# A change to a kernel

A Trainium2 kernel in Tile for eight cores. Each change is traced through the code before it is run; then its result is given, and at the end why.

## The inputs

From the reference program:

~~~python
kernel_name = 'mk_seq_postln_d1_jaxref_r2_eba977'
~~~

The reference program's inputs, by name, type and shape, before any split over the cores:

~~~text
L0_attn_query: bfloat16 [16, 1024, 512]
L0_attn_key_param: bfloat16 [1, 32, 512]
L0_attn_Wq: bfloat16 [512, 512]
L0_attn_bq: bfloat16 [512]
L0_attn_Wk: bfloat16 [512, 512]
L0_attn_bk: bfloat16 [512]
L0_attn_Wv: bfloat16 [512, 512]
L0_attn_bv: bfloat16 [512]
L0_attn_Wo: bfloat16 [512, 512]
L0_attn_bo: bfloat16 [512]
L0_ffn_Win: bfloat16 [512, 64]
L0_ffn_bin_: bfloat16 [64]
L0_ffn_W1: bfloat16 [64, 16]
L0_ffn_b1: bfloat16 [64, 16]
L0_ffn_W2: bfloat16 [64, 16]
L0_ffn_b2: bfloat16 [64]
L0_ffn_Wout: bfloat16 [64, 512]
L0_ffn_bout: bfloat16 [512]
~~~

## The kernel

This version passes the check below.

~~~python
from contextlib import ExitStack
import numpy as np
from concourse import mybir
from concourse.masks import make_identity
from concourse.replica_groups import get_cc_xor_peer_info
BF = mybir.dt.bfloat16
F32 = mybir.dt.float32
I32 = mybir.dt.int32
ALU = mybir.AluOpType
ACTF = mybir.ActivationFunctionType
AX = mybir.AxisListType
ET = mybir.EngineType
R = 8
G = 2
NT = 16
EPS = 1e-5
SCALE = 1.0 / np.sqrt(32.0)
def input_shard_spec():
    return {"L0_attn_query": (("core_a", "core_b", "hbm"), None, None)}
def kernel(tc, ins, outs):
    nc = tc.nc
    x = ins["L0_attn_query"].rearrange("b t d -> (b t) d")
    out = outs[0].rearrange("b t d -> (b t) d")
    GRP = [list(range(8))]
    W = lambda n: (ins[n][:, :] if len(ins[n].shape) == 2 else ins[n][:] if len(ins[n].shape) == 1 else ins[n])
    es = ExitStack()
    cp = es.enter_context(tc.sbuf_pool(name="const", bufs=1))
    dsts = [cp.tile([128, 7, G, 512], BF, name=f"d{r}") for r in range(R)]
    xs = cp.tile([128, NT, 512], BF, name="xs")
    xT = cp.tile([128, 4, 2048], BF, name="xT")
    ident = cp.tile([128, 128], BF, name="ident")
    make_identity(nc, ident[:])
    ones_bf = cp.tile([128, 128], BF, name="ones_bf")
    nc.vector.memset(ones_bf[:], 1.0)
    Wqk = cp.tile([128, 4, 512], BF, name="Wqk")
    crow = cp.tile([1, 512], BF, name="crow")
    Vbd = cp.tile([128, 16, 128], BF, name="Vbd")
    wo = cp.tile([128, 4, 512], BF, name="wo")
    W2c = cp.tile([128, 4, 66], BF, name="W2c")
    boW = cp.tile([1, 66], BF, name="boW")
    boB = cp.tile([128, 512], BF, name="boB")
    WinX = cp.tile([128, 4, 66], BF, name="WinX")
    Dm = cp.tile([128, 9, 65], BF, name="Dm")
    Tc = cp.tile([128, 8, 128], BF, name="Tc")
    Wx = cp.tile([65, 512], BF, name="Wx")
    binc = cp.tile([128, 1], F32, name="binc")
    cst = cp.tile([65, 1], F32, name="cst")
    epsc = cp.tile([128, 1], F32, name="epsc")
    nc.vector.memset(epsc[:], EPS)
    mask = cp.tile([128, 16, 8], F32, name="mask")
    nc.gpsimd.memset(mask[:], 1.0)
    nc.gpsimd.memset(mask[:, :, 0:1], 0.0)
    invk = cp.tile([128, 16, 8], F32, name="invk")
    for j in range(8):
        nc.gpsimd.memset(invk[:, :, j:j + 1], 1.0 / (j + 1))
    wp = es.enter_context(tc.sbuf_pool(name="work", bufs=2))
    pz = es.enter_context(tc.psum_pool(name="pz", bufs=2))
    pt = es.enter_context(tc.psum_pool(name="pt", bufs=2))
    py = es.enter_context(tc.psum_pool(name="py", bufs=3))
    pmx = es.enter_context(tc.psum_pool(name="pmx", bufs=1))
    pm_ = pt
    MX = {}
    def mx(n):
        if n not in MX:
            MX[n] = pmx.tile([128, 512], F32, name="mx", tag="mx")
        return MX[n]
    S = nc.scalar
    V = nc.vector
    T = nc.tensor
    P = nc.gpsimd
    fl = lambda t: t[:].rearrange("p a b -> p (a b)")
    scr = [dsts[r][:].rearrange("p a b c -> p (a b c)") for r in range(R)]
    def big(r, i, n=512):
        return scr[r][:, i * 512:i * 512 + 4 * n].rearrange("p (k n) -> p k n", k=4)
    wk, wq, wv = big(7, 0), big(7, 4), big(7, 8)
    wqT, woT = big(6, 0), big(6, 4)
    win = scr[6][:, 8 * 512:8 * 512 + 256].rearrange("p (k n) -> p k n", k=4)
    KTb = scr[6][:, 9 * 512:10 * 512].rearrange("p (k n) -> p k n", k=4)
    KT = scr[6][:, 10 * 512:11 * 512].rearrange("p (k j n) -> p k j n", k=4, j=4)
    woutb = scr[5][0:64, 0:512]
    kp = scr[5][0:32, 512:1024]
    brow = scr[5][0:16, 1024:1152]
    borow = scr[5][0:1, 1536:2048]
    bvrow = scr[5][0:1, 2048:2560]
    boutr = scr[5][0:1, 2560:3072]
    on512 = scr[5][:, 3072:3200]
    w1b, b1b, w2b = (scr[5][:, 3200 + 8 * i:3208 + 8 * i] for i in range(3))
    binb = scr[5][:, 3232:3233]
    b2b = scr[5][0:64, 3234:3235]
    S.activation(out=epsc[:, :], in_=epsc[:, :], func=ACTF.Sqrt)
    V.memset(epsc[:], EPS)
    nc.sync.dma_start(out=kp, in_=W("L0_attn_key_param")[0, :, :])
    nc.sync.dma_start(out=wk, in_=W("L0_attn_Wk").rearrange("(k p) n -> p k n", p=128))
    for i, n in enumerate(["bq", "bk", "bv", "bo"]):
        S.dma_start(out=brow[4 * i:4 * i + 4, :], in_=W(f"L0_attn_{n}").rearrange("(k p) -> k p", p=128))
    S.dma_start(out=borow, in_=W("L0_attn_bo").rearrange("(o n) -> o n", o=1))
    S.dma_start(out=bvrow, in_=W("L0_attn_bv").rearrange("(o n) -> o n", o=1))
    nc.sync.dma_start(out=wq, in_=W("L0_attn_Wq").rearrange("(k p) n -> p k n", p=128))
    for hg in range(4):
        for b in range(2):
            o = b * 1024 + hg * 256
            nc.sync.dma_start(out=xs[64 * b:64 * b + 64, 4 * hg:4 * hg + 4, :], in_=x[o:o + 256, :].rearrange("(h p) d -> p h d", p=64))
    nc.sync.dma_start(out=wv, in_=W("L0_attn_Wv").rearrange("(k p) n -> p k n", p=128))
    nc.sync.dma_start(out=wo[:], in_=W("L0_attn_Wo").rearrange("(k p) n -> p k n", p=128))
    nc.sync.dma_start(out=win, in_=W("L0_ffn_Win").rearrange("(k p) n -> p k n", p=128))
    nc.sync.dma_start(out=woutb, in_=W("L0_ffn_Wout"))
    nc.sync.dma_start(out=boutr, in_=W("L0_ffn_bout").rearrange("(o n) -> o n", o=1))
    for hf in range(2):
        ps = slice(64 * hf, 64 * hf + 64)
        hs = slice(8 * hf, 8 * hf + 8)
        nc.sync.dma_start(out=w1b[ps, :], in_=W("L0_ffn_W1")[:, hs])
        nc.sync.dma_start(out=b1b[ps, :], in_=W("L0_ffn_b1")[:, hs])
        nc.sync.dma_start(out=w2b[ps, :], in_=W("L0_ffn_W2")[:, hs])
        nc.sync.dma_start(out=binb[ps, :], in_=W("L0_ffn_bin_").rearrange("(p o) -> p o", o=1))
    nc.sync.dma_start(out=b2b, in_=W("L0_ffn_b2").rearrange("(p o) -> p o", o=1))
    def pT(shape, dt=F32, name="pp"):
        return pm_.tile(shape, dt, name=name, tag="t")
    bcol = cp.tile([128, 4, 4], F32, name="bcol")
    bqb = cp.tile([128, 4], BF, name="bqb")
    kpT = cp.tile([128, 4, 32], BF, name="kpT")
    ktf = cp.tile([128, 4, 32], F32, name="ktf")
    V.memset(KTb, 0.0)
    P.memset(Vbd[:], 0.0)
    pk = pT([128, 4, 32], BF)
    for c in range(4):
        T.transpose(out=pk[:, c, :], in_=kp[:, c * 128:(c + 1) * 128], identity=ident[0:32, 0:32])
    V.tensor_copy(out=kpT[:], in_=pk[:])
    pb = pT([128, 16], BF)
    T.transpose(out=pb[:], in_=brow, identity=ident[0:16, 0:16])
    V.tensor_copy(out=fl(bcol), in_=pb[:])
    V.tensor_copy(out=bqb[:], in_=bcol[:, 0, :])
    pkt = pT([128, 4, 32])
    for k in range(4):
        for c in range(4):
            T.matmul(out=pkt[:, k, :], lhsT=wk[:, c, k * 128:(k + 1) * 128], rhs=kpT[:, c, :], start=(c == 0), stop=(c == 3))
    V.tensor_tensor(out=ktf[:], in0=pkt[:], in1=bcol[:, 1, :].unsqueeze(2).to_broadcast([128, 4, 32]), op=ALU.add)
    for h in range(4):
        q = slice(32 * h, 32 * h + 32)
        V.tensor_scalar(out=KTb[q, :, q], in0=ktf[q, :, :], scalar1=float(SCALE), scalar2=None, op0=ALU.mult)
    for k in range(4):
        pw = pt.tile([128, 512], BF, name="pw", tag="t")
        for c in range(4):
            T.transpose(out=pw[:, c * 128:(c + 1) * 128], in_=wq[:, c, k * 128:(k + 1) * 128], identity=ident[:])
        S.copy(out=wqT[:, k, :], in_=pw[:])
    for c in range(4):
        pq = pT([128, 512])
        for k in range(4):
            T.matmul(out=pq[:, k * 128:(k + 1) * 128], lhsT=wqT[:, k, c * 128:(c + 1) * 128], rhs=KTb[:, k, :], start=True, stop=True)
        S.copy(out=Wqk[:, c, :], in_=pq[:])
    pc = pT([1, 512])
    for k in range(4):
        T.matmul(out=pc[:, k * 128:(k + 1) * 128], lhsT=bqb[:, k:k + 1], rhs=KTb[:, k, :], start=True, stop=True)
    S.copy(out=crow[:], in_=pc[:])
    pbb = pT([128, 512])
    T.matmul(out=pbb[:], lhsT=ones_bf[0:1, :], rhs=borow, start=True, stop=True)
    S.copy(out=boB[:], in_=pbb[:])
    for h in range(NT):
        ptx = (pt.tile([128, 4, 128], BF, name="ptx", tag="t") if h % 2 else py.tile([128, 4, 128], BF, name="ptx2", tag="yp"))
        for c in range(4):
            T.transpose(out=ptx[:, c, :], in_=xs[:, h, c * 128:(c + 1) * 128], identity=ident[:])
        (S.copy if h % 3 == 2 else V.tensor_copy)(out=xT[:, :, h * 128:(h + 1) * 128], in_=ptx[:])
    def xbias(lo, hi):
        for h in range(lo, hi):
            P.tensor_tensor(out=xs[:, h, :], in0=xs[:, h, :], in1=boB[:], op=ALU.add)
    xbias(0, 6)
    def prep_v():
        for j in range(4):
            S.copy(out=KT[:, :, j, :], in_=ktf[:])
        pv = pT([128, 16, 32])
        for c in range(4):
            T.matmul(out=fl(pv), lhsT=KT[:, c, :, :].rearrange("p a b -> p (a b)"), rhs=wv[:, c, :], start=(c == 0), stop=False)
        T.matmul(out=fl(pv), lhsT=ones_bf[0:1, :], rhs=bvrow, start=False, stop=True)
        for j in range(4):
            q = slice(32 * j, 32 * j + 32)
            S.copy(out=Vbd[q, :, q], in_=pv[q, :, :])
    def prep_wo():
        for c in range(4):
            pw = pt.tile([128, 512], BF, name="pw", tag="t")
            for k in range(4):
                T.transpose(out=pw[:, k * 128:(k + 1) * 128], in_=wo[:, k, c * 128:(c + 1) * 128], identity=ident[:])
            S.copy(out=woT[:, c, :], in_=pw[:])
    def prep_win():
        V.memset(on512, 1.0 / 512)
        pm = pT([128, 64])
        for c in range(4):
            T.matmul(out=pm[:], lhsT=on512, rhs=win[:, c, :], start=(c == 0), stop=(c == 3))
        V.memset(WinX[:, :, 64:65], 1.0)
        V.memset(WinX[:, :, 65:66], 0.0)
        V.tensor_tensor(out=WinX[:, :, 0:64], in0=win, in1=pm[:].unsqueeze(1).to_broadcast([128, 4, 64]), op=ALU.subtract)
        p2 = pT([128, 4, 65])
        for k in range(4):
            for c in range(4):
                T.matmul(out=p2[:, k, :], lhsT=woT[:, c, k * 128:(k + 1) * 128], rhs=WinX[:, c, 0:65], start=(c == 0), stop=(c == 3))
        S.copy(out=W2c[:, :, 0:65], in_=p2[:])
        V.tensor_tensor(out=W2c[:, :, 65:66], in0=p2[:, :, 64:65], in1=W2c[:, :, 64:65], op=ALU.subtract)
        bob = cp.tile([128, 4], BF, name="bob")
        V.tensor_copy(out=bob[:], in_=bcol[:, 3, :])
        p3 = pT([1, 66])
        for c in range(4):
            T.matmul(out=p3[:], lhsT=bob[:, c:c + 1], rhs=WinX[:, c, :], start=(c == 0), stop=(c == 3))
        V.tensor_copy(out=boW[:], in_=p3[:])
        V.tensor_tensor(out=boW[:, 65:66], in0=p3[:, 64:65], in1=boW[:, 64:65], op=ALU.subtract)
    f8 = lambda name, n=8: cp.tile([128, n], F32, name=name)
    w1f, b1f, w2f, pos, sgn, aw, ws, th, ln, cw = (f8(n) for n in ("w1f", "b1f", "w2f", "pos", "sgn", "aw", "ws", "th", "ln", "cw"))
    aw2 = f8("aw2", 9)
    c0 = f8("c0", 1)
    id2 = cp.tile([128, 65], BF, name="id2")
    chl = cp.tile([128, 2], BF, name="chl")
    def prep_f1():
        P.tensor_copy(out=w1f[:], in_=w1b)
        P.tensor_copy(out=b1f[:], in_=b1b)
        P.tensor_copy(out=w2f[:], in_=w2b)
        P.tensor_copy(out=binc[:], in_=binb)
        P.tensor_scalar(out=pos[:], in0=w1f[:], scalar1=0.0, scalar2=None, op0=ALU.is_ge)
        P.tensor_scalar(out=sgn[:], in0=pos[:], scalar1=2.0, scalar2=-1.0, op0=ALU.mult, op1=ALU.add)
        P.tensor_tensor(out=aw[:], in0=w1f[:], in1=sgn[:], op=ALU.mult)
        P.tensor_scalar(out=aw[:], in0=aw[:], scalar1=1e-6, scalar2=None, op0=ALU.max)
        P.tensor_tensor(out=ws[:], in0=aw[:], in1=sgn[:], op=ALU.mult)
        P.tensor_tensor(out=aw2[:, 0:8], in0=aw[:], in1=w2f[:], op=ALU.mult)
        P.tensor_scalar(out=ln[:], in0=pos[:], scalar1=-1.0, scalar2=None, op0=ALU.add)
        P.tensor_tensor(out=ln[:], in0=ln[:], in1=aw2[:, 0:8], op=ALU.mult)
        P.tensor_tensor(out=cw[:], in0=w2f[:], in1=b1f[:], op=ALU.mult)
        P.tensor_tensor(out=cw[:], in0=cw[:], in1=pos[:], op=ALU.mult)
        P.memset(id2[:, 64:65], 0.0)
        P.tensor_tensor(out=id2[:, 0:64], in0=ident[:, 0:64], in1=ident[:, 64:128], op=ALU.add)
    def prep_f2():
        V.reciprocal(out=ws[:], in_=ws[:])
        V.tensor_reduce(out=aw2[:, 8:9], in_=ln[:], axis=AX.X, op=ALU.add)
        V.tensor_reduce(out=c0[:], in_=cw[:], axis=AX.X, op=ALU.add)
        V.scalar_tensor_tensor(out=th[:], in0=b1f[:], scalar=-1.0, in1=ws[:], op0=ALU.mult, op1=ALU.mult)
        S.copy(out=Tc[:], in_=th[:].unsqueeze(2).to_broadcast([128, 8, 128]))
        for h in range(9):
            P.tensor_scalar(out=Dm[:, h, :], in0=id2[:], scalar1=aw2[:, h:h + 1], scalar2=None, op0=ALU.mult)
        V.tensor_copy(out=chl[:, 0:1], in_=c0[:])
        V.tensor_tensor(out=chl[:, 1:2], in0=c0[:], in1=chl[:, 0:1], op=ALU.subtract)
        pcs = pT([64, 2])
        T.matmul(out=pcs[:], lhsT=id2[:, 0:64], rhs=chl[:], start=True, stop=True)
        V.memset(cst[64:65, :], 1.0)
        V.tensor_tensor(out=cst[0:64, :], in0=pcs[:, 0:1], in1=b2b, op=ALU.add)
        V.tensor_tensor(out=cst[0:64, :], in0=cst[0:64, :], in1=pcs[:, 1:2], op=ALU.add)
    def prep_f3():
        wsum = cp.tile([64, 1], F32, name="wsum")
        bsum = cp.tile([1, 1], F32, name="bsum")
        junkw = wp.tile([128, 512], BF, name="junk", bufs=1)
        S.activation(out=junkw[0:64, :], in_=woutb, func=ACTF.Copy, scale=-1.0 / 512, accum_out=wsum[:])
        S.activation(out=Wx[0:64, :], in_=woutb, func=ACTF.Identity, bias=wsum[:])
        S.activation(out=junkw[0:1, :], in_=boutr, func=ACTF.Copy, scale=-1.0 / 512, accum_out=bsum[:])
        S.activation(out=Wx[64:65, :], in_=boutr, func=ACTF.Identity, bias=bsum[:])
    def newton(d):
        rl = wp.tile([128, 16, 32], F32, name="rl", bufs=1)
        ri = wp.tile([128, 16, 32], F32, name="ri", bufs=1)
        Sm = wp.tile([128, 16], F32, name="nS", bufs=1)
        C = wp.tile([128, 16], F32, name="nC", bufs=1)
        V.tensor_scalar(out=ri[:], in0=d[:], scalar1=0.0, scalar2=None, op0=ALU.is_gt)
        V.tensor_scalar(out=rl[:], in0=d[:], scalar1=0.0, scalar2=None, op0=ALU.max)
        V.tensor_reduce(out=C[:], in_=ri[:], axis=AX.X, op=ALU.add)
        V.tensor_reduce(out=Sm[:], in_=rl[:], axis=AX.X, op=ALU.add)
        V.reciprocal(out=C[:], in_=C[:])
        V.scalar_tensor_tensor(out=Sm[:], in0=Sm[:], scalar=-1.0, in1=C[:], op0=ALU.add, op1=ALU.mult)
        V.tensor_tensor(out=d[:], in0=d[:], in1=Sm[:].unsqueeze(2).to_broadcast([128, 16, 32]), op=ALU.subtract)
    fz = cp.tile([128, 32], F32, name="fz")
    V.memset(fz[:], 0.0)
    LIM = 16.001
    xTj = xT[:].rearrange("p c (n j) -> p c j n", j=16)
    U = [dict() for _ in range(NT)]
    H = [dict() for _ in range(NT)]
    ATs = {}
    def pe_z(n):
        k, jg = n // 4, n % 4
        zp = U[n]["z"] = pz.tile([128, 16, 32], F32, name="zp", tag="z")
        T.matmul(out=zp[:].rearrange("p (j h) s -> p j (h s)", j=4), lhsT=ones_bf[0:1, :], rhs=crow[:, k * 128:(k + 1) * 128].unsqueeze(1).to_broadcast([1, 4, 128]), start=True, stop=False)
        for j in range(4):
            for c in range(4):
                T.matmul(out=zp[:, 4 * j:4 * j + 4, :].rearrange("p a b -> p (a b)"), lhsT=xTj[:, c, 4 * jg + j, :], rhs=Wqk[:, c, k * 128:(k + 1) * 128], start=False, stop=(j == 3 and c == 3))
    def dve_max(n, lo, hi):
        if lo == 0:
            U[n]["t8"] = wp.tile([128, 16, 8], F32, name="t8")
        for h in range(lo, hi):
            V.max(out=U[n]["t8"][:, h, :], in_=U[n]["z"][:, h, :])
    def dve_tau(n, i):
        if i == 0:
            U[n]["cum"] = wp.tile([128, 16, 8], F32, name="cum")
        cum = U[n]["cum"]
        if i == 0:
            V.tensor_tensor_scan(out=fl(cum), data0=fl(mask), data1=fl(U[n]["t8"]), initial=0.0, op0=ALU.mult, op1=ALU.add)
        elif i == 1:
            V.scalar_tensor_tensor(out=fl(cum), in0=fl(cum), scalar=-1.0, in1=fl(invk), op0=ALU.add, op1=ALU.mult)
        else:
            tau = U[n]["tau"] = wp.tile([128, 16], F32, name="tau")
            V.tensor_reduce(out=tau[:], in_=cum[:], axis=AX.X, op=ALU.max)
    def dve_d(n):
        d = U[n]["d"] = wp.tile([128, 16, 32], F32, name="d", bufs=4)
        V.tensor_tensor(out=d[:].rearrange("p (h j) s -> p j h s", h=4), in0=U[n]["z"][:].rearrange("p (j h) s -> p j h s", j=4), in1=U[n]["tau"][:].rearrange("p (j h) -> p j h", j=4).unsqueeze(3).to_broadcast([128, 4, 4, 32]), op=ALU.subtract)
    def act_relu(n):
        A = U[n]["A"] = wp.tile([128, 4, 4, 32], BF, name="A", bufs=4)
        U[n]["Av"] = A[:].rearrange("p h j s -> p (h j s)")
        U[n]["dv"] = fl(U[n]["d"])
        U[n]["T"] = wp.tile([128, 1], F32, name="T", bufs=4)
        S.activation(out=U[n]["Av"], in_=U[n]["dv"], func=ACTF.Relu, accum_out=U[n]["T"][:])
    def dve_bad(n):
        bad = U[n]["bad"] = wp.tile([128, 2], BF, name="bad")
        for i, k in enumerate((n - 1, n - 2)):
            if 0 <= k < NT:
                V.tensor_scalar(out=bad[:, i:i + 1], in0=U[k]["T"][:], scalar1=LIM, scalar2=(256.0 if i else 1.0), op0=ALU.is_gt, op1=ALU.mult)
    def pe_flag(n):
        U[n]["pf"] = mx(n)[0:1, 0:1]
        ks = [i for i, k in enumerate((n - 1, n - 2)) if 0 <= k < NT]
        for i in ks:
            T.matmul(out=U[n]["pf"], lhsT=ones_bf[:, 0:1], rhs=U[n]["bad"][:, i:i + 1], start=(i == ks[0]), stop=(i == ks[-1]))
    def act_fi(n):
        U[n]["fi"] = wp.tile([1, 1], I32, name="fi")
        S.copy(out=U[n]["fi"][:], in_=U[n]["pf"])
    def finish(d, Av, dv):
        for _ in range(2):
            newton(d)
        V.tensor_scalar(out=Av, in0=dv, scalar1=0.0, scalar2=0.0, op0=ALU.max, op1=ALU.add, accum_out=fz[:, 0:1])
        fy = wp.tile([128, 32], F32, name="fy", bufs=1)
        V.transpose(out=fy[:], in_=fz[:])
        fm = wp.tile([128, 1], F32, name="fm", bufs=1)
        V.tensor_reduce(out=fm[:], in_=fy[:], axis=AX.X, op=ALU.max)
        fq = wp.tile([1, 4], F32, name="fq", bufs=1)
        for b in range(4):
            V.tensor_copy(out=fq[:, b:b + 1], in_=fm[32 * b:32 * b + 1, :])
        f1 = wp.tile([1, 1], F32, name="f1", bufs=1)
        V.tensor_reduce(out=f1[:], in_=fq[:], axis=AX.X, op=ALU.max)
        fi2 = wp.tile([1, 1], I32, name="fi2", bufs=1)
        V.tensor_scalar(out=fi2[:], in0=f1[:], scalar1=LIM, scalar2=None, op0=ALU.is_gt)
        rv2 = V.value_load(fi2[0:1, 0:1], min_val=0, max_val=1)
        with tc.If(rv2 > 0, preferred_fallthrough_block=False):
            for _ in range(20):
                newton(d)
            V.tensor_scalar(out=Av, in0=dv, scalar1=0.0, scalar2=None, op0=ALU.max)
    def dve_if(n):
        rv = V.value_load(U[n]["fi"][0:1, 0:1], min_val=0, max_val=128 * 257)
        with tc.If(rv > 0):
            k = n - 1
            if k < NT:
                newton(U[k]["d"])
                V.tensor_scalar(out=U[k]["Av"], in0=U[k]["dv"], scalar1=0.0, scalar2=0.0, op0=ALU.max, op1=ALU.add, accum_out=U[k]["T"][:])
            k = n - 2
            if k >= 0:
                with tc.If(rv > 255, preferred_fallthrough_block=False):
                    finish(U[k]["d"], U[k]["Av"], U[k]["dv"])
    def pe_AT(n):
        k, jg = n // 4, n % 4
        pta = U[n]["pta"] = pt.tile([128, 4, 128], BF, name="pta", tag="t")
        for h in range(4):
            T.transpose(out=pta[:, h, :], in_=U[n]["A"][:, h, :, :].rearrange("p j s -> p (j s)"), identity=ident[:])
    def act_AT(n):
        k, jg = n // 4, n % 4
        if jg == 0:
            ATs[k] = wp.tile([128, 4, 4, 128], BF, name="AT")
        S.copy(out=ATs[k][:, :, jg, :], in_=U[n]["pta"][:])
    def pe_OT(h):
        po = H[h]["po"] = pt.tile([128, 512], F32, name="po", tag="t")
        for jg in range(4):
            T.matmul(out=po[:, jg * 128:(jg + 1) * 128], lhsT=Vbd[:, h, :], rhs=ATs[h // 4][:, h % 4, jg, :].rearrange("p (n b l) -> p b n l", b=2, l=4), start=True, stop=True)
    def act_OT(h):
        OT = H[h]["OT"] = wp.tile([128, 4, 128], BF, name="OT")
        (V.tensor_copy if h >= 12 else S.copy)(out=fl(OT), in_=H[h]["po"][:])
    def pe_s(h):
        OT = H[h]["OT"]
        o = 4 + 66 * (h % 2)
        ps = H[h]["ps"] = mx(SL)[:, o:o + 66]
        for c in range(4):
            T.matmul(out=ps, lhsT=xT[:, c, h * 128:(h + 1) * 128], rhs=WinX[:, c, :], start=(c == 0), stop=False)
        for c in range(4):
            T.matmul(out=ps, lhsT=OT[:, c, :], rhs=W2c[:, c, :], start=False, stop=False)
        T.matmul(out=ps, lhsT=ones_bf[0:1, :], rhs=boW[:], start=False, stop=True)
    def pe_y(h):
        OT = H[h]["OT"]
        yp = H[h]["yp"] = (pz.tile([128, 512], F32, name="yz", tag="z") if h in (13, 15) else py.tile([128, 512], F32, name="yp", tag="yp"))
        T.matmul(out=yp[:], lhsT=ident[:], rhs=xs[:, h, :], start=True, stop=False)
        for c in range(4):
            T.matmul(out=yp[:], lhsT=OT[:, c, :], rhs=wo[:, c, :], start=False, stop=(c == 3))
    def dve_nm(h):
        H[h]["nm"] = wp.tile([128, 1], F32, name="nm", bufs=6)
        sj = wp.tile([128, 2], F32, name="sj")
        V.tensor_scalar(out=sj[:], in0=H[h]["ps"][:, 64:66], scalar1=-1.0 / 512, scalar2=0.0, op0=ALU.mult, op1=ALU.add, accum_out=H[h]["nm"][:])
        H[h]["sr"] = wp.tile([128, 64], F32, name="sr", bufs=4)
        V.tensor_copy(out=H[h]["sr"][:], in_=H[h]["ps"][:, 0:64])
    def act_sq1(h):
        H[h]["q1"] = wp.tile([128, 1], F32, name="q1", bufs=4)
        junk = wp.tile([128, 512], BF, name="junk", bufs=1)
        S.activation(out=junk[:], in_=H[h]["yp"][:], func=ACTF.Square, bias=H[h]["nm"][:], accum_out=H[h]["q1"][:])
    def act_sqrt1(h):
        H[h]["stdc"] = wp.tile([128, 65], BF, name="stdc", bufs=4)
        S.activation(out=H[h]["stdc"][:], in_=H[h]["q1"][:].to_broadcast([128, 65]), func=ACTF.Sqrt, scale=1.0 / 512, bias=epsc[:])
    def dve_r1(h):
        H[h]["r1"] = wp.tile([128, 1], F32, name="r1", bufs=4)
        V.reciprocal(out=H[h]["r1"][:], in_=H[h]["stdc"][:, 0:1])
        H[h]["e2"] = wp.tile([128, 1], F32, name="e2", bufs=5)
        V.tensor_scalar(out=H[h]["e2"][:], in0=H[h]["q1"][:], scalar1=EPS / 512, scalar2=EPS * EPS, op0=ALU.mult, op1=ALU.add)
    def act_sn(h):
        sn = H[h]["sn"] = wp.tile([128, 2, 64], BF, name="sn")
        sb = H[h]["sr"][:].unsqueeze(1).to_broadcast([128, 2, 64])
        if h >= 12:
            V.tensor_scalar(out=sn[:], in0=sb, scalar1=H[h]["r1"][:], scalar2=None, op0=ALU.mult)
        else:
            S.activation(out=sn[:], in_=sb, func=ACTF.Copy, scale=H[h]["r1"][:])
    def pe_sT(h):
        H[h]["pst"] = pm_.tile([128, 2, 128], BF, name="pst", tag="t")
        T.transpose(out=H[h]["pst"][:, 0, :], in_=H[h]["sn"][:].rearrange("p a b -> p (a b)"), identity=ident[:])
        T.transpose(out=H[h]["pst"][0:65, 1, :], in_=H[h]["stdc"][:], identity=ident[:])
    def act_sT(h):
        H[h]["sT"] = wp.tile([128, 128], BF, name="sT")
        if h >= 12:
            V.tensor_scalar(out=H[h]["sT"][:], in0=H[h]["pst"][:, 0, :], scalar1=binc[:], scalar2=None, op0=ALU.add)
        else:
            S.activation(out=H[h]["sT"][:], in_=H[h]["pst"][:, 0, :], func=ACTF.Identity, bias=binc[:])
        H[h]["stdB"] = wp.tile([65, 128], BF, name="stdB", bufs=3)
        S.copy(out=H[h]["stdB"][:], in_=H[h]["pst"][0:65, 1, :])
    def dve_u(h):
        u = H[h]["u"] = wp.tile([128, 8, 128], BF, name="u", bufs=1)
        V.tensor_tensor(out=u[:], in0=H[h]["sT"][:].unsqueeze(1).to_broadcast([128, 8, 128]), in1=Tc[:], op=ALU.max)
    def pe_g(h):
        o = 140 + 128 * (h % 2)
        pg = H[h]["pg"] = mx(SL)[0:65, o:o + 128]
        T.matmul(out=pg, lhsT=Dm[:, 8, :], rhs=H[h]["sT"][:], start=True, stop=False)
        for i in range(8):
            T.matmul(out=pg, lhsT=Dm[:, i, :], rhs=H[h]["u"][:, i, :], start=False, stop=(i == 7))
    def dve_g(h):
        gT = H[h]["gT"] = wp.tile([65, 128], BF, name="gT")
        V.scalar_tensor_tensor(out=gT[:], in0=H[h]["pg"], scalar=cst[:], in1=H[h]["stdB"][:], op0=ALU.add, op1=ALU.mult)
    def pe_f(h):
        T.matmul(out=H[h]["yp"][:], lhsT=H[h]["gT"][:], rhs=Wx[:], start=False, stop=True, skip_group_check=True)
    def act_sq2(h):
        H[h]["q2"] = wp.tile([128, 1], F32, name="q2", bufs=4)
        junk = wp.tile([128, 512], BF, name="junk", bufs=1)
        S.activation(out=junk[:], in_=H[h]["yp"][:], func=ACTF.Square, bias=H[h]["nm"][:], accum_out=H[h]["q2"][:])
        S.activation(out=H[h]["q2"][:], in_=H[h]["q2"][:], func=ACTF.Sqrt, scale=1.0 / 512, bias=H[h]["e2"][:])
    def dve_r2(h):
        H[h]["r2"] = wp.tile([128, 1], F32, name="r2")
        V.reciprocal(out=H[h]["r2"][:], in_=H[h]["q2"][:])
        H[h]["nr"] = wp.tile([128, 1], F32, name="nr")
        V.tensor_tensor(out=H[h]["nr"][:], in0=H[h]["nm"][:], in1=H[h]["r2"][:], op=ALU.mult)
    def act_out(h):
        if h % 2 and h >= 12:
            V.tensor_scalar(out=xs[:, h, :], in0=H[h]["yp"][:], scalar1=H[h]["r2"][:], scalar2=H[h]["nr"][:], op0=ALU.mult, op1=ALU.add)
        else:
            S.activation(out=xs[:, h, :], in_=H[h]["yp"][:], func=ACTF.Identity, scale=H[h]["r2"][:], bias=H[h]["nr"][:])
    def on(f, i, *a):
        if 0 <= i < NT:
            f(i, *a)
    HS = {n: [n - 6] for n in range(6, 18)}
    HS[18] = [12, 13]
    HS[19] = [14, 15]
    U += [dict(), dict()]
    def every(f, hs):
        for h in hs:
            f(h)
    def upto(f, i, hi, *a):
        if 1 <= i < hi:
            f(i, *a)
    with tc.manual_schedule(engines={ET.PE, ET.Activation, ET.DVE}):
        pe_z(0)
        for n in range(23):
            SL = n
            ha, hb, hc, hd = (HS.get(n - i, []) for i in range(4))
            every(pe_g, hc)
            every(pe_OT, ha)
            on(act_relu, n - 1)
            every(act_sqrt1, hb)
            every(act_OT, ha)
            on(dve_max, n, 0, 3)
            every(dve_r2, hd)
            upto(dve_bad, n, NT + 2)
            upto(pe_flag, n, NT + 2)
            every(act_out, hd)
            on(dve_max, n, 3, 16)
            every(dve_r1, hb)
            every(dve_g, hc)
            upto(act_fi, n, NT + 2)
            every(act_sn, hb)
            on(pe_z, n + 1)
            every(pe_sT, hb)
            every(act_sT, hb)
            on(dve_tau, n, 0)
            every(pe_f, hc)
            every(act_sq2, hc)
            every(pe_s, ha)
            every(pe_y, ha)
            on(dve_tau, n, 1)
            every(dve_nm, ha)
            on(dve_tau, n, 2)
            every(act_sq1, ha)
            on(dve_d, n)
            upto(dve_if, n, NT + 2)
            every(dve_u, hb)
            on(pe_AT, n - 2)
            on(act_AT, n - 2)
            if n == 0:
                prep_f1()
                prep_v()
            elif n == 1:
                prep_wo()
            elif n == 2:
                prep_win()
            elif n == 3:
                prep_f2()
                xbias(6, NT)
            elif n == 4:
                prep_f3()
    with tc.collective(replica_groups=GRP, sems=R, shared_outs=[d[:] for d in dsts]) as cc:
        for arm in tc.SwitchCoreId([ET.Pool], n=128):
            rank = arm.logical % 8
            for r in range(R):
                if rank == 0:
                    tot = 0
                    for s in range(1, 8):
                        tot += bin(get_cc_xor_peer_info(arm.logical + s, s, node_id_4=arm.node_id_4).peer_dma_mask).count("1")
                    cc.wait_entry_barrier(synchronizes=[])
                    cc.wait_inc(cc.sems[r], tot, acquire=[dsts[r][:]])
                else:
                    p = get_cc_xor_peer_info(arm.logical, rank, node_id_4=arm.node_id_4)
                    cc.remote_dma(dsts[r][:, rank - 1, :, :], xs[:, 2 * r:2 * r + 2, :], remote_sem=cc.sems[r], pid=p.peer_pid, routing_id=p.peer_routing_id, dma_engine_mask=p.peer_dma_mask)
    for arm in tc.SwitchCoreId([ET.SP], n=128):
        if arm.logical % 8 != 0:
            continue
        for r in range(R):
            for s in range(8):
                for b in range(2):
                    o = s * 2048 + b * 1024 + r * G * 64
                    src = xs[64 * b:64 * b + 64, 2 * r:2 * r + 2, :] if s == 0 else dsts[r][64 * b:64 * b + 64, s - 1, :, :]
                    nc.sync.dma_start(out=out[o:o + G * 64, :].rearrange("(g p) d -> p g d", p=64), in_=src)
    es.close()
~~~

## The check

Each version is built for the chip and then run in the instruction-level simulator with its race detector on. The run must end, and the outputs must be finite and agree with the reference within bounds. A version can fail by a data race, a semaphore race, a deadlock, NaN or inf, wrong values, a read of memory that it has not written, or a refusal by the build. The simulator fills memory that was never written with NaN and refuses most reads of bytes that still belong to an earlier tile. Tile gives a tile its slot at its first write; tiles of one tag take their slots in the order in which the code first writes them, while other ready work may be reordered; a deadlock over slots is found when the kernel is built.

## Change 1, to the kernel above

~~~diff
--- before.py
+++ after.py
@@ -411,7 +411,7 @@
         H[h]["stdB"] = wp.tile([65, 128], BF, name="stdB", bufs=3)
         S.copy(out=H[h]["stdB"][:], in_=H[h]["pst"][0:65, 1, :])
     def dve_u(h):
-        u = H[h]["u"] = wp.tile([128, 8, 128], BF, name="u", bufs=1)
+        u = H[h]["u"] = wp.tile([128, 8, 128], BF, name="u", bufs=2)
         V.tensor_tensor(out=u[:], in0=H[h]["sT"][:].unsqueeze(1).to_broadcast([128, 8, 128]), in1=Tc[:], op=ALU.max)
     def pe_g(h):
         o = 140 + 128 * (h % 2)
@@ -459,13 +459,13 @@
             ha, hb, hc, hd = (HS.get(n - i, []) for i in range(4))
             every(pe_g, hc)
             every(pe_OT, ha)
-            on(act_relu, n - 1)
+            every(act_sq1, hb)
             every(act_sqrt1, hb)
-            every(act_OT, ha)
             on(dve_max, n, 0, 3)
             every(dve_r2, hd)
             upto(dve_bad, n, NT + 2)
             upto(pe_flag, n, NT + 2)
+            every(act_OT, ha)
             every(act_out, hd)
             on(dve_max, n, 3, 16)
             every(dve_r1, hb)
@@ -481,12 +481,12 @@
             every(pe_s, ha)
             every(pe_y, ha)
             on(dve_tau, n, 1)
-            every(dve_nm, ha)
             on(dve_tau, n, 2)
-            every(act_sq1, ha)
             on(dve_d, n)
+            on(act_relu, n)
             upto(dve_if, n, NT + 2)
             every(dve_u, hb)
+            every(dve_nm, ha)
             on(pe_AT, n - 2)
             on(act_AT, n - 2)
             if n == 0:
~~~

### Trace

1. The hunks, in order.
   - `u` goes from `bufs=1` to `bufs=2`, 2048 more bytes per partition.
   - At the loop top, `on(act_relu, n - 1)` leaves and `every(act_sq1, hb)` enters. It reads `yp` and `nm`, and writes `q1` and `junk`.
   - `act_OT(ha)` moves below `pe_flag` (`po`, `OT`).
   - `dve_nm(ha)` moves behind `dve_u` (bank `mx`; `nm`, `sj`, `sr`).
   - `act_sq1(ha)` leaves its old place, and `act_relu(n)` enters after `dve_d(n)` (`d`, `A`, `T`).

2. Space. In bytes, with small tiles rounded to 32:
   - `dsts` take 8 x 14336 = 114688, and `xs` and `xT` 32768, making 147456. The other constants bring it to about 170624.
   - In the work pool, `junk` and the newton tiles take 5248, `d` 8192, `A` 4096 and `AT` 8192. `t8`, `cum` and `OT` take 4096, `u` now 4096, and the small tiles about 5536. That is 39456.
   - The total is 210080. The Trainium skill's SBUF page gives about 208 KiB usable, or 212992. Some 2.9 KB remain, thin but positive.

3. Does `act_sq1` find its bytes? `hb` at trip n is `HS[n-1]`, the `ha` of trip n-1.
   - At n=7, hb=[1]; `pe_y(1)` and `dve_nm(1)` ran in trip 7 only if ha=[1], so the indices need fixing in the next step.

4. Correction: `HS[6]=[0]` and `HS[7]=[1]`. At n=7, ha=[1] and hb=[0]; `pe_y(0)` and `dve_nm(0)` ran in trip 6.
   - At n=20, hb=[14,15], written in trip 19.
   - `act_sqrt1(hb)` follows `act_sq1(hb)` on ACT, so `q1` exists first; `dve_r1` comes later in the trip.

5. Could `act_sq1` square a sum that already holds the FFN term? `pe_f` adds into `yp` for `hc`, one trip later: h=0 is squared in trip 7 and added to in trip 8. Tile's dependency orders that write after the read.

6. Is `yp` held longer? Its last readers stay `act_sq2` and `act_out`. `act_out(hd)` in trip n comes before `pe_y(ha)`, so three `py` slots cover the rows of trips n-3 to n-1 and free one for n. The yz tiles 13 and 15 come after `pe_z(15)` in trip 14. Slots balance.

7. `act_relu(n)` reads `d(n)`, written just above.
   - `dve_bad(n)` reads `T(n-1)` and `T(n-2)`, now from trips n-1 and n-2. At n=1 only `T(0)` is read; at n=17 only `T(15)`.
   - `dve_if(n)` rewrites `d`, `A` and `T` of n-1 and possibly finishes n-2, after their relus. `pe_AT(n-2)` still follows.
   - Could `A(n)` overwrite a live slot? With four slots it takes `A(n-4)`, transposed in trip n-2. `T(n-4)` and `d(n-4)` also had their last use in trip n-2.

8. `act_OT` and tag "t": does a pt slot get stuck?
   - Trip 18 writes `po(12)`, `po(13)`, then `pst(11)`. The two `po` take slots of `pst(10)` and `pta(15)`, both emptied in trip 17. `pst(11)` needs `act_OT(12)`, which is on DVE and still ahead of `pe_sT` in the code.
   - Moving past `pe_flag` adds no need: `pe_flag` writes `mx`, and `dve_bad` is ahead of the copy on DVE. `pe_s` and `pe_y` still follow `act_OT`, so `OT` is written before use.

9. The single `mx` bank: `mx(n)` is first written by `pe_g(hc)` or `pe_flag` in trip n, and needs every reader of `mx(n-1)` gone. `dve_nm(ha)` is now the last DVE reader, at the end of trip n-1.
   - Trip 19 is the sharp case: hb=[12,13], so DVE issues `dve_u(12)`, `dve_u(13)`, then `dve_nm(14)` and `dve_nm(15)`. With one `u` slot, `dve_u(13)` would await `pe_g(12)` in trip 20, which needs `mx(20)` and so `dve_nm(14)` behind it: a cycle.
   - With two slots, `u(12)` takes the slot of `u(10)`, read in trip 18, and `u(13)` that of `u(11)`, read by `pe_g(11)` at the top of trip 19. Neither waits on trip 20.
   - Trip 20: `u(14)` and `u(15)` need `pe_g(12)` and `pe_g(13)` at that trip's top, and those have all inputs. The cycle is absent.

10. Remaining consumers of the moved `dve_nm`: `sr` (four slots) is read by `act_sn` in trip t+1, and `nm` (six) lasts to `dve_r2` in t+3. At `nm(15)` the slot is that of `nm(9)`, finished in trip 18. PE order is untouched, so `start` flags clear bits in the same sequence as before. All `junk` writers are on ACT.

11. Forecast: no fault was found. The riskiest place is `dve_nm` behind `dve_u` in trip 19, closed by `name="u", bufs=2`. The SBUF margin is the residual doubt.

Verdict before the run: it passes the check (chance of passing: 88 in 100).

### Result

The version passed the check.

## Why change 1 passed

A near version deadlocked:

~~~text
concourse.bass_interp.DeadlockException: Deadlock detected!
Tile u_7084 (needed by I-7085, InstTensorTensor from kernel.py::415) is waiting for a slot of tag 'u' (without tag= or offset=, a tile's tag is its name) of pool 'work' (bufs=1); all of that tag's slots are held by u_7082.
Tile mx_7096 (needed by I-7097, InstMatmult from kernel.py::419) is waiting for a slot of tag 'mx' (without tag= or offset=, a tile's tag is its name) of pool 'pmx' (bufs=1); all of that tag's slots are held by mx_6980.
If the tiles on a line above must be live at the same time, raise bufs= for their tag or give some of them another tag.
[cut]
~~~

From that version to this one:

~~~diff
--- before.py
+++ after.py
@@ -412,5 +412,5 @@
         S.copy(out=H[h]["stdB"][:], in_=H[h]["pst"][0:65, 1, :])
     def dve_u(h):
-        u = H[h]["u"] = wp.tile([128, 8, 128], BF, name="u", bufs=1)
+        u = H[h]["u"] = wp.tile([128, 8, 128], BF, name="u", bufs=2)
         V.tensor_tensor(out=u[:], in0=H[h]["sT"][:].unsqueeze(1).to_broadcast([128, 8, 128]), in1=Tc[:], op=ALU.max)
     def pe_g(h):
~~~

The riskiest move is `every(dve_nm, ha)` going behind `every(dve_u, hb)`, because `dve_nm` reads the single `mx` bank. In trip 19 hb is [12, 13] and ha is [14, 15], so DVE issues two `dve_u`, then `dve_nm(14)` and `dve_nm(15)`.

With one `u` slot, `dve_u(13)` needs `pe_g(12)`, issued at the top of trip 20. That `pe_g` first writes trip 20's `mx`, whose only slot is held until `dve_nm(14)` and `dve_nm(15)`, queued behind `dve_u(13)`, have read it. The near version's message shows both halves: `u_7084` waits for `u_7082`, and `mx_7096` waits for `mx_6980`. It names no row numbers; trip 19 is the likely one, as the first with two rows in hb.

`name="u", bufs=2` breaks the loop: u(12) and u(13) take the slots of u(10) and u(11), whose `pe_g` readers sit in trips 18 and 19. The original kernel lived with one `u` because `dve_nm` stood before `dve_u`. The deciding rule, from the code and the message: a tile waits for its tag's slot, and `manual_schedule` keeps the DVE order written. The simulator pass says nothing of a chip run (not run).

The trace in hindsight. Step 9 decided it: it named the `u`/`mx` cycle, which the near version's message bears out, its trip, and the second slot, which the pass bears out. Step 3 is false in "At n=7, hb=[1]": `HS[6]` is [0], so hb is [0], as step 4 corrected. The SBUF total of 210080 bytes recounts and leaves about 2,700 of about 212,800; the build settles that residual doubt. The pt, py, `A`, `T`, `d` and `nm` slot claims of steps 6, 7, 8 and 10 hold on recount.

To carry over. When a reader of a single-slot tile is moved behind another instruction on an in-order queue, check what slot that instruction waits for and whether its release needs the single-slot tile. Test the trips that carry two rows, not only the usual one.
